# A change to a kernel

A Trainium2 kernel in raw Bass. Each change is traced through the code before it is run; then its result is given, and at the end why.

## The inputs

From the reference program:

~~~python
kernel_name = 'mk_decoder_postln_d1_seqx_r4_eae3f8'
~~~

The reference program's inputs, by name, type and shape:

~~~text
x: float32 [64, 128, 256]
ctx_768: float32 [64, 128, 192]
L0_attn_time_decay: float32 [256]
L0_attn_time_first: float32 [256]
L0_attn_Wk: float32 [256, 256]
L0_attn_Wv: float32 [256, 256]
L0_attn_Wr: float32 [256, 256]
L0_attn_Wo: float32 [256, 256]
L0_attn_ln_gamma: float32 [256]
L0_attn_ln_beta: float32 [256]
L0_xattn_Wq: float32 [256, 512]
L0_xattn_Wk: float32 [192, 512]
L0_xattn_Wv: float32 [192, 512]
L0_xattn_Wout: float32 [512, 256]
L0_xattn_bout: float32 [256]
L0_ffn_group_centroids: float32 [8, 256]
L0_ffn_expert_centroids: float32 [32, 256]
L0_ffn_bias: float32 [32]
L0_ffn_wg: float32 [32, 256, 512]
L0_ffn_wu: float32 [32, 256, 512]
L0_ffn_wd: float32 [32, 512, 256]
L0_ffn_sg: float32 [256, 512]
L0_ffn_su: float32 [256, 512]
L0_ffn_sd: float32 [512, 256]
~~~

## The kernel

This version passes the check below. Parts that the changes do not touch are left out, as marked.

~~~python
from contextlib import ExitStack
import concourse.bass as bass
from concourse import mybir
F32 = mybir.dt.float32
F32R = mybir.dt.float32r
I32 = mybir.dt.int32
U32 = mybir.dt.uint32
ALU = mybir.AluOpType
ACT = mybir.ActivationFunctionType
AX = mybir.AxisListType
P = 128
B, T, D = 64, 128, 256
TG = 4
NG = B // TG
GW = TG * T
GX = TG * D
DC = D // P
# ... lines 18 to 22 left out
HC = HID // P
E, G, K = 32, 8, 4
# ... lines 25 to 34 stand in the diff
EPS = 1e-5
SCALE = DH ** -0.5
NEG = 1e9
def rows(x, g, j=0, n=TG):
    return x[:, bass.ds(g * GX + j * D, n * D)]
def grouped(ap, n=TG):
    return ap.rearrange("p (t d) -> p t d", t=n)
def apart(eng, past):
    eng.sem_inc(past, 1)
ONE = 1
DMA = 16
def begin(eng, *counts, dma=()):
    for c in counts:
        eng.sem_inc(c, ONE)
    for c in dma:
        eng.sem_inc(c, DMA)
class Parts:
    def __init__(self, nc, ctx, tag):
        self.nc, self.ctx, self.tag = nc, ctx, tag
    def sb(self, name, shape, dt=F32):
        return self.ctx.enter_context(self.nc.sbuf_tensor(self.tag + name, shape, dt))
    def bank(self, name):
        return self.ctx.enter_context(self.nc.psum_tensor(self.tag + name, [P, 512], F32))
    def sem(self, name):
        return self.ctx.enter_context(self.nc.semaphore(self.tag + name))
def setup_stage(nc, k, dram):
    with ExitStack() as ctx:
        p = Parts(nc, ctx, "c_")
        td, tf = p.sb("td", [P, DC]), p.sb("tf", [P, DC])
        zero, ones = p.sb("zero", [P, T]), p.sb("ones", [P, T])
# ... lines 65 to 71 left out
        iot, squared = p.sem("iot"), p.sem("squared")
        with nc.Block() as block:
# ... lines 74 to 84 left out
            def _(pool):
# ... lines 86 to 92 left out
                pool.affine_select(out=k.ident[:], in_=k.ident[:], compare_op=ALU.not_equal, fill=1.0, base=0,
                                   pattern=[[-1, P]], channel_multiplier=1).then_inc(ident, 1)
                pool.affine_select(out=k.before[:], in_=k.before[:], compare_op=ALU.is_gt, fill=0.0, base=0,
                                   pattern=[[1, P]], channel_multiplier=-1).then_inc(tri, 1)
                first = k.keep[:].rearrange("p (b t) -> p b t", b=TG)[:, :, 0:1]
# ... lines 98 to 104 stand in the diff
            def _(act):
# ... lines 106 to 109 left out
            def _(dve):
                dve.memset(zero[:], 0.0).then_inc(table, 1)
# ... lines 112 to 149 left out
        run, y = p.sb("run", [P, DC, GW]), p.sb("y", [P, DC, GW])
# ... lines 151 to 158 left out
        w_in, x_in = p.sem("w_in"), p.sem("x_in")
        stat_rdy, mv_rdy, ve_rdy, rs_rdy, off_rdy = (p.sem(n) for n in ("stat", "mv", "ve", "rs", "off"))
        xn_rdy, t_done, xnt_rdy = p.sem("xn"), p.sem("t_done"), p.sem("xnt")
# ... lines 162 to 165 left out
        def at_least(g, n):
            return not isinstance(g, int) or g >= n
# ... lines 168 to 286 left out
                def rstd(g, mv_s, used, ve_s, rs_s, off_s, mv_t, ve_t, nm_t, rs_t, off_t):
                    if at_least(g, 1):
                        pool.wait_ge(used, ONE + g)
                    pool.wait_ge(mv_s, ONE + g + 1)
                    apart(pool, k.past_pool)
                    pool.tensor_scalar(ve_t[:], mv_t[:, :, 1], EPS, None, ALU.add).then_inc(ve_s, 1)
                    pool.tensor_scalar(nm_t[:], mv_t[:, :, 0], -1.0, None, ALU.mult).then_inc(ve_s, 1)
                    pool.wait_ge(ve_s, ONE + 2 * (g + 1))
                    pool.tensor_tensor(rs_t[:], ve_t[:], k.mhalf[:], ALU.pow).then_inc(rs_s, 1)
                    pool.wait_ge(rs_s, ONE + g + 1)
                    pool.tensor_tensor(off_t[:], nm_t[:], rs_t[:], ALU.mult).then_inc(off_s, 1)
# ... lines 298 to 385 left out
class Plan:
    def __init__(self, k, p):
# ... lines 388 to 404 stand in the diff
            ins.then_inc(self.step, 1)
            dve.wait_ge(self.step, done[0])
# ... lines 407 to 409 left out
        for s in range(1, NSET):
            then(dve.tensor_scalar(more[:], taken[:], float(s * SETW), None, ALU.is_gt))
            then(dve.tensor_tensor(n_items[:], n_items[:], more[:], ALU.add))
# ... lines 413 to 434 stand in the diff
        sp.wait_ge(self.plan_in, 32)
def attention_stage(nc, k, dram):
    with ExitStack() as ctx:
# ... lines 438 to 440 left out
        xs, xt = p.sb("xs", [P, TG, D]), p.sb("xt", [P, DC, GW])
# ... lines 442 to 455 left out
        zero = p.sb("zero", [P, D])
# ... lines 457 to 464 left out
        dif, ex = p.sb("dif", [P, TG, K]), p.sb("ex", [P, TG, K])
        esum, er = p.sb("esum", [P, TG]), p.sb("er", [P, TG])
        hot, hit = p.sb("hot", [P, TG, K, E]), p.sb("hit", [P, TG, K, E])
        mask, sofar = p.sb("mask", [P, TG, E]), p.sb("sofar", [P, TG, E])
# ... lines 469 to 478 stand in the diff
        bank_v, bank_o = p.bank("v"), p.bank("o")
        w_in, wo_in = p.sem("w_in"), p.sem("wo_in")
        c_in = [p.sem(f"c_in{i}") for i in range(2)]
        a_done, a_out = ([p.sem(f"{n}{i}") for i in range(2)] for n in ("a_done", "a_out"))
        s_done, nb_rdy, e_rdy = p.sem("s_done"), p.sem("nb"), p.sem("e")
        rden_rdy, n_rdy, t_done, t_out = p.sem("rden"), p.sem("n"), p.sem("t_done"), p.sem("t_out")
        v_done, ot_rdy, o_done, h_rdy = p.sem("v_done"), p.sem("ot"), p.sem("o_done"), p.sem("h")
        xb_rdy, stat_rdy, mv_rdy, ve_rdy = p.sem("xb"), p.sem("stat"), p.sem("mv"), p.sem("ve")
        rs_rdy, x2_rdy, x2_out, xs_rdy = p.sem("rs"), p.sem("x2"), p.sem("x2_out"), p.sem("xs")
        rxs_rdy, nms_rdy, nrm_rdy, ex_rdy = p.sem("rxs"), p.sem("nms"), p.sem("nrm"), p.sem("ex")
        step, mask_rdy, slot_rdy, dif_rdy = p.sem("step"), p.sem("mask"), p.sem("slot"), p.sem("dif")
        scattered, tok_rdy = p.sem("scattered"), p.sem("tok")
        COUNTED = K + TG
        blank_rdy, blanked, half_rdy = p.sem("blank_rdy"), p.sem("blanked"), p.sem("half_rdy")
        INVERTED, GROUPED, CHOSEN, STEPS = 2, 11, 15, 23
        plan = Plan(k, p)
# ... lines 495 to 505 left out
        def whole(h):
# ... lines 507 to 512 left out
        def upto(h, kind, m):
# ... lines 514 to 517 left out
        def groups(eng, slot):
            for b in range(TG):
                slot(0, 0, b)
            def two(i):
                for par in (1, 0):
                    g = 2 * i + (1 if par else 2)
                    for b in range(TG):
                        slot(g, par, b)
            two(0)
            with eng.Fori(1, (NG - 2) // 2) as i:
                two(i)
            for b in range(TG):
                slot(NG - 1, 1, b)
# ... lines 531 to 534 left out
        with nc.Block() as block:
            @block.sync
            def _(sp):
                begin(sp, dma=(w_in, wo_in, *c_in, x2_out, filled, blanked))
                sp.dma_start(wq[:], dram["wq"].rearrange("(c p) n -> p c n", p=P)).then_inc(w_in, 16)
                sp.dma_start(wk[:], dram["wxk"].rearrange("(c p) n -> p c n", p=CC)).then_inc(w_in, 16)
                sp.dma_start(ct[0][:], ctx_d[:, :, 0:GW]).then_inc(c_in[0], 16)
                sp.dma_start(wv[:], dram["wxv"].rearrange("(c p) n -> p c n", p=CC)).then_inc(w_in, 16)
# ... lines 543 to 560 stand in the diff
                        for n in range(2):
                            sp.wait_ge(a_done[n], ONE + before(g + 1, n))
                            apart(sp, k.past_sp)
                        sp.dma_start(ct[par][:], ctx_d[:, :, bass.ds((g + 2) * GW, GW)]).then_inc(c_in[par], 16)
# ... lines 565 to 567 left out
                with sp.Fori(2, (NG - 2) // 2) as i:
                    turnover(i)
# ... lines 570 to 577 stand in the diff
                begin(pe, *a_done, s_done, t_done, v_done, o_done)
                def fill(g, par, b, f):
                    for kind, m, i in jobs(g, b, f):
                        out = bank_a[i]
                        pe.wait_ge(a_out[i], ONE + before(g, i) + upto(g, kind, m) - 1)
# ... lines 583 to 716 left out
                def normed(g):
                    act.wait_ge(nms_rdy, ONE + g + 1)
                    for j in range(TG):
                        last = act.activation(rows(k.x, g, j, 1), rows(k.x, g, j, 1), ACT.Identity,
                                              bias=off[:, j:j + 1], scale=rs[:, j:j + 1])
                    last.then_inc(x2_rdy, 1)
# ... lines 723 to 746 left out
            def _(pool):
                pool.memset(zero[:], 0.0).then_inc(zero_rdy, 1)
                begin(pool, xs_rdy, xb_rdy, ve_rdy, rs_rdy, rxs_rdy, nms_rdy, nrm_rdy, tok_rdy, mask_rdy)
# ... lines 750 to 757 stand in the diff
                def stage(g):
                    pool.tensor_copy(xs[:], grouped(rows(k.x, g))).then_inc(xs_rdy, 1)
                    pool.tensor_tensor(grouped(rows(k.x, g)), grouped(rows(k.x, g)),
                                       k.bout[:, None, :].to_broadcast([P, TG, D]), ALU.add).then_inc(xb_rdy, 1)
                def rstd(g, first=False):
                    pool.wait_ge(mv_rdy, ONE + g + 1)
                    apart(pool, k.past_pool)
                    pool.tensor_scalar(ve[:], mv[:, :, 1], EPS, None, ALU.add).then_inc(ve_rdy, 1)
                    pool.tensor_scalar(nms[:], mv[:, :, 0], -1.0, None, ALU.mult).then_inc(ve_rdy, 1)
                    pool.tensor_scalar(dvar[:], mv[:, :, 1], float(D), None, ALU.mult).then_inc(ve_rdy, 1)
                    pool.wait_ge(ve_rdy, ONE + 3 * (g + 1))
                    if not first:
                        pool.wait_ge(x2_rdy, ONE + g)
                    pool.tensor_tensor(rs[:], ve[:], k.mhalf[:], ALU.pow).then_inc(rs_rdy, 1)
                    pool.wait_ge(rs_rdy, ONE + g + 1)
                    pool.tensor_tensor(off[:], nms[:], rs[:], ALU.mult).then_inc(nms_rdy, 1)
# ... lines 774 to 787 left out
                def counted(r):
# ... lines 789 to 801 left out
                    apart(pool, k.past_pool)
                def scatter(r, batches, paced):
                    for j in batches:
# ... lines 805 to 811 stand in the diff
                        elif paced:
                            pool.wait_ge(t_done, ONE + 2 * (TG * (r + 3) + 2))
                        apart(pool, k.past_pool)
# ... lines 815 to 827 stand in the diff
                        for i in range(2):
                            pool.wait_ge(a_done[i], ONE + before(g + 1, i) + upto(g + 1, "t", i))
                        apart(pool, k.past_pool)
# ... lines 831 to 858 left out
            def _(dve):
# ... lines 860 to 917 left out
                def place(r):
                    then = Steps(r, CHOSEN)
                    h = r + 3
                    dve.wait_ge(a_out[0], ONE + before(h, 0) + upto(h, "rp", 0))
                    then(dve.tensor_scalar(base[:], esel[:], float(ES), None, ALU.mult))
                    dve.wait_ge(ex_rdy, ONE + r + 1)
# ... lines 924 to 930 stand in the diff
                    then(dve.tensor_tensor(far[:], far[:], pos[:], ALU.add))
                    dve.tensor_tensor(slot_i[:], far[:], base[:], ALU.add).then_inc(slot_rdy, 1)
                    assert then.done == STEPS, then.done
# ... lines 934 to 1019 left out
def split_product(pe, out, chunks):
    last = None
    for n, ((lh, ll), (rh, rl)) in enumerate(chunks):
        for t, (a, b) in enumerate(((lh, rh), (lh, rl), (ll, rh))):
            last = pe.matmul(out, a, b, start=(n == 0 and t == 0), stop=(n == len(chunks) - 1 and t == 2))
    return last
def expert_stage(nc, k, dram):
    with ExitStack() as ctx:
        p = Parts(nc, ctx, "e_")
        raw_g = [p.sb(f"raw_g{i}", [P, DC, HID]) for i in range(2)]
        raw_u = [p.sb(f"raw_u{i}", [P, DC, HID]) for i in range(2)]
        raw_d = [p.sb(f"raw_d{i}", [P, HC, D]) for i in range(2)]
# ... lines 1032 to 1039 stand in the diff
        hid = [p.sb(f"hid{i}", [P, SETW]) for i in range(2)]
        ht = [[p.sb(f"ht{i}{h}", [P, HC, SETW], F32R) for h in "hl"] for i in range(2)]
        out = [p.sb(f"out{i}", [RT, TI, D]) for i in range(2)]
        bank_t = [p.bank(f"t{i}") for i in range(2)]
        bank_g = [p.bank(f"g{i}") for i in range(2)]
        bank_u = [p.bank(f"u{i}") for i in range(2)]
# ... lines 1046 to 1052 stand in the diff
        wh_rdy, wl_rdy, out_rdy = p.sem("wh"), p.sem("wl"), p.sem("out")
# ... lines 1054 to 1060 stand in the diff
        PIECES = [(raw_g, wg, 0), (raw_g, wg, 1), (raw_u, wu, 0), (raw_u, wu, 1)]
        assert len(PIECES) == HC == 4 and DC == 2
        def at_least(w, n):
            return not isinstance(w, int) or w >= n
        def items_of(eng):
            return eng.value_load(k.plan[0:1, 2:3], min_val=1, max_val=E * NSET)
        def rounds(eng, first, again):
# ... lines 1068 to 1072 left out
            more = eng.value_load(k.plan[0:1, 3:4], min_val=0, max_val=E * NSET - 1) // 2
            return more + 1, more * 2 + 1
        with nc.Block() as block:
            @block.sync
            def _(sp):
# ... lines 1078 to 1099 left out
                def load_down(w, a):
                    e = expert(w)
# ... lines 1102 to 1130 stand in the diff
                                          (dest_in[a], used)):
                        sp.wait_ge(landed, DMA + 16 * times)
                        apart(sp, k.past_sp)
            @block.gpsimd
            def _(pool):
# ... lines 1136 to 1145 left out
                def down_low(w, par):
                    if at_least(w, 2):
                        pool.wait_ge(d_done, ONE + NP * (w - 1))
                    for m in range(HC):
# ... lines 1150 to 1169 stand in the diff
                    gather(1, 1, 0)
                    item(0, 0, 0)
                    item(1, 1, 0)
                def again(i):
# ... lines 1174 to 1189 stand in the diff
                def turn(w, a, i):
                    pe.wait_ge(x_in[a], 16 * TI * (i + 1))
# ... lines 1192 to 1198 left out
                def up(w, a):
                    pe.wait_ge(xl_rdy, ONE + DC * (w + 1))
                    pe.wait_ge(wl_rdy, ONE + HC * (w + 1))
                    for m in range(HC):
                        job = HC * w + m
                        for wt, bank, used, done in ((wg, bank_g, sg_rdy, g_done), (wu, bank_u, hid_rdy, u_done)):
                            if at_least(job, 2):
                                pe.wait_ge(used, ONE + job - 1)
# ... lines 1207 to 1210 left out
                def down(w, a):
# ... lines 1212 to 1222 stand in the diff
                def first():
# ... lines 1224 to 1236 left out
                used, last = rounds(pe, first, again)
                down(last, 1)
            @block.scalar
            def _(act):
# ... lines 1241 to 1265 left out
                def item(w, a, i):
                    for m in range(HC):
                        job = HC * w + m
                        act.wait_ge(g_done, ONE + job + 1)
                        if at_least(job, 2):
                            act.wait_ge(hid_rdy, ONE + job - 1)
                        act.activation(sg[m % 2][:], bank_g[m % 2][:, 0:SETW], ACT.Silu).then_inc(sg_rdy, 1)
                        weights_high(w + 1, 1 - a, i + a, m)
                        if m:
                            hidden_high(w, a, m - 1)
                    hidden_high(w, a, HC - 1)
                    turned(w + 1)
                    down_high(w, a, i)
# ... lines 1279 to 1284 left out
                def again(i):
                    item(2 * i, 0, i)
                    item(2 * i + 1, 1, i)
                rounds(act, first, again)
# ... lines 1289 to 1295 stand in the diff
                    dve.tensor_tensor(parts[par][1][:, c, :], raw[par][:, c, :], parts[par][0][:, c, :].bitcast(F32),
                                      ALU.subtract).then_inc(wl_rdy, 1)
# ... lines 1298 to 1306 left out
                def item(w, a):
                    for m in range(HC):
                        job = HC * w + m
                        dve.wait_ge(sg_rdy, ONE + job + 1)
                        dve.wait_ge(u_done, ONE + job + 1)
                        if at_least(job, 2):
                            dve.wait_ge(hl_rdy, ONE + job - 1)
                        dve.tensor_tensor(hid[m % 2][:], sg[m % 2][:], bank_u[m % 2][:, 0:SETW], ALU.mult)\
                           .then_inc(hid_rdy, 1)
                        weights_low(w + 1, 1 - a, m)
                        if m:
                            hidden_low(w, a, m - 1)
                    hidden_low(w, a, HC - 1)
                    turned(w + 1)
                def gated(w, a, i):
                    dve.wait_ge(dest_in[a], DMA + 16 * (i + 1))
                    gate = dest[a][:].bitcast(F32)
# ... lines 1324 to 1331 stand in the diff
                    turned(0)
                    item(0, 0)
# ... lines 1334 to 1340 left out
                used, last = rounds(dve, first, again)
                gated(last, 1, used - 1)
def combine_stage(nc, k, dram):
    with ExitStack() as ctx:
        p = Parts(nc, ctx, "f_")
# ... lines 1346 to 1351 stand in the diff
        stat, mv = p.sb("stat", [P, TG, 6]), p.sb("mv", [P, TG, 2])
        ve, rs = p.sb("ve", [P, TG]), p.sb("rs", [P, TG])
        bank_t = [p.bank(f"t{i}") for i in range(2)]
        bank_g = [p.bank(f"g{i}") for i in range(2)]
# ... lines 1356 to 1369 stand in the diff
            group(0, 0, 0)
            group(1, 1, 0)
            with eng.Fori(1, NG // 2 - 1) as i:
                group(2 * i, 0, i)
                group(2 * i + 1, 1, i)
            group(NG - 2, 0, NG // 2 - 1)
            group(NG - 1, 1, NG // 2 - 1)
        def is_last(g):
            return isinstance(g, int) and g == NG - 1
# ... lines 1379 to 1423 stand in the diff
                def turn(g, a, i):
                    pe.wait_ge(xs_in[a], DMA + 16 * (i + 1))
# ... lines 1426 to 1453 left out
                def group(g, a, i):
                    up(g)
                    if not is_last(g):
                        turn(g + 1, 1 - a, i + a)
                    if at_least(g, 1):
                        down(g - 1, 1 - a)
# ... lines 1460 to 1464 left out
            def _(act):
# ... lines 1466 to 1476 left out
                def group(g, a, i):
                    for m in range(HC):
                        job = HC * g + m
                        act.wait_ge(g_done, ONE + job + 1)
                        if at_least(job, 2):
                            act.wait_ge(hid_rdy, ONE + job - 1)
                        act.activation(sg[m % 2][:], bank_g[m % 2][:], ACT.Silu).then_inc(sg_rdy, 1)
                        if m:
                            hidden_high(g, a, m - 1)
                    hidden_high(g, a, HC - 1)
                    if not is_last(g):
                        turned(g + 1)
# ... lines 1489 to 1494 left out
            def _(dve):
# ... lines 1496 to 1501 left out
                def hidden_low(g, a, m):
                    dve.wait_ge(hh_rdy, ONE + HC * g + m + 1)
# ... lines 1504 to 1510 stand in the diff
                        dve.wait_ge(d_done, ONE + 2 * g + h + 1)
                        dve.tensor_tensor(res[a][:, 2 * h:2 * h + 2, :],
                                          bank_d[h][:].rearrange("p (t d) -> p t d", t=2),
                                          acc[a][:, 2 * h:2 * h + 2, :], ALU.add).then_inc(sum_rdy, 1)
                def moments(g, a):
                    dve.wait_ge(sum_rdy, ONE + 2 * (g + 1))
# ... lines 1517 to 1526 left out
                def normed(g, a):
                    dve.wait_ge(rs_rdy, ONE + g + 1)
                    for j in range(TG):
                        last = dve.tensor_scalar(res[a][:, j, :], res[a][:, j, :], mv[:, j, 0:1], rs[:, j:j + 1],
                                                 ALU.subtract, ALU.mult)
                    last.then_inc(res_rdy, 1)
                def group(g, a, i):
                    for m in range(HC):
                        job = HC * g + m
                        dve.wait_ge(sg_rdy, ONE + job + 1)
                        dve.wait_ge(u_done, ONE + job + 1)
                        if at_least(job, 2):
                            dve.wait_ge(hl_rdy, ONE + job - 1)
                        dve.tensor_tensor(hid[m % 2][:], sg[m % 2][:], bank_u[m % 2][:], ALU.mult).then_inc(hid_rdy, 1)
                        if m:
# ... lines 1542 to 1554 stand in the diff
                       .then_inc(xl_rdy, 1)
                for i, w in enumerate((wg, wu, wd)):
                    dve.wait_ge(wh_rdy, i + 1)
                    dve.tensor_tensor(w[1][:], raw[i][:], w[0][:].bitcast(F32), ALU.subtract).then_inc(wl_rdy, 1)
# ... lines 1559 to 1566 left out
def build(nc, dram):
    with ExitStack() as ctx:
        def sb(name, shape, dt=F32):
            return ctx.enter_context(nc.sbuf_tensor(name, shape, dt))
        k = Kept()
        k.ident, k.before, k.ones = sb("ident", [P, P]), sb("before", [P, P]), sb("ones", [P, P])
        k.mhalf = sb("mhalf", [P, TG])
        k.td, k.tf, k.gam, k.bet = (sb(n, [P, DC]) for n in ("td", "tf", "gam", "bet"))
        k.decay, k.keep = sb("decay", [P, DC, T]), sb("keep", [P, GW])
# ... lines 1576 to 1588 stand in the diff
            attention_stage(nc, k, dram)
# ... lines 1590 to 1614 left out
~~~

## The check

Each version is built for the chip and then run in the instruction-level simulator with its race detector on. The run must end, and the outputs must be finite and agree with the reference within bounds. A version can fail by a data race, a semaphore race, a deadlock, NaN or inf, wrong values, a read of memory that it has not written, or a refusal by the build. The simulator fills memory that was never written with NaN and refuses most reads of bytes that still belong to an earlier tile. The race detector takes semaphore waits and drains, with what follows from them, as order. Queue order serves between TensorE's matmuls and transposes, except in the row-tile case below; on another engine it does not order a compute instruction's write after an earlier compute instruction's read, whatever the distance. It also counts as data races, when nothing orders them, two engines on one PSUM bank and 32-partition quadrant, reads included; two matmuls from different row tiles of one tiling mode into one bank and quadrant; and two Pool instructions in which different Q7 cores both read or both write the same 16 partitions, the cores being counted from each operand's start partition. A wait on an engine's compute instruction covers its earlier compute instructions. Most reads of SBUF or PSUM bytes last written under another tensor's name are refused, padding included.

## Change 1, to the kernel above

~~~diff
--- before.py
+++ after.py
@@ -25,10 +25,11 @@
 EG = E // G
 NTOP = G // 2
 CAP = int(B * T / E * K * 1.25)
-TI, RT = 4, 112
+TI, RT = 2, 128
 SETW = TI * RT
 NSET = -(-CAP // SETW)
 ES = NSET * SETW
+PARTS = -(-(E * NSET + 3) // P)
 SLOTS = E * ES
 FAR = 4 * SLOTS
 BLANKS = max(n for n in range(1, P + 1) if (E * NSET + 1) % n == 0)
@@ -98,7 +99,6 @@
                 pool.memset(first, 0.0).then_inc(tri, 1)
                 pool.iota(k.iota_e[:], pattern=[[1, E]], base=0, channel_multiplier=0,
                           allow_small_or_imprecise_dtypes=True).then_inc(iot, 1)
-                pool.iota(k.tok[:], pattern=[[T, TG]], base=0, channel_multiplier=1).then_inc(iot, 1)
                 pool.wait_ge(cent, 1)
                 pool.tensor_tensor(nrm[:, 1:2], nrm[:, 0:1], half[0:G + E, :], ALU.pow).then_inc(root, 1)
             @block.scalar
@@ -388,17 +388,18 @@
         self.k = k
         self.taken, self.n_items, self.more = (p.sb(n, [P, E]) for n in ("taken", "n_items", "more"))
         self.ones, self.upto, self.whole = (p.sb(n, [P, E]) for n in ("p_ones", "upto", "whole"))
-        self.item, self.col, self.col_i = p.sb("item", [P, 1]), p.sb("col", [P, 4]), p.sb("col_i", [P, 4], I32)
+        self.item, self.col = p.sb("item", [P, PARTS]), p.sb("col", [P, PARTS, 4])
+        self.col_i = p.sb("col_i", [P, PARTS, 4], I32)
         self.item_rdy, self.total, self.step, self.listed, self.plan_in = \
             (p.sem(n) for n in ("item_rdy", "total", "plan_step", "listed", "plan_in"))
     def totals(self, pe, bank):
         pe.matmul(bank[:, 0:E], self.k.ones[:], self.k.count[:], start=True, stop=True).then_inc(self.total, 1)
     def numbers(self, pool):
-        pool.iota(self.item[:], pattern=[[0, 1]], base=0, channel_multiplier=1,
+        pool.iota(self.item[:], pattern=[[P, PARTS]], base=0, channel_multiplier=1,
                   allow_small_or_imprecise_dtypes=True).then_inc(self.item_rdy, 1)
     def make(self, dve, bank):
         taken, n_items, more, ones = self.taken, self.n_items, self.more, self.ones
-        upto, whole, item, col, col_i = self.upto, self.whole, self.item, self.col, self.col_i
+        upto, whole, item = self.upto, self.whole, self.item
         done = [0]
         def then(ins):
             done[0] += 1
@@ -413,22 +414,24 @@
         then(dve.memset(ones[:], 1.0))
         then(dve.tensor_tensor_scan(upto[:], ones[:], n_items[:], 0.0, ALU.mult, ALU.add))
         dve.wait_ge(self.item_rdy, 1)
-        then(dve.tensor_scalar(whole[:], upto[:], item[:, 0:1], None, ALU.is_le))
-        then(dve.tensor_reduce(col[:, 0:1], whole[:], AX.X, ALU.add))
-        then(dve.tensor_tensor(more[:], n_items[:], whole[:], ALU.mult))
-        then(dve.tensor_reduce(col[:, 1:2], more[:], AX.X, ALU.add))
-        then(dve.tensor_tensor(col[:, 2:3], item[:], col[:, 1:2], ALU.subtract))
-        then(dve.tensor_scalar(col[:, 2:3], col[:, 2:3], float(SETW), None, ALU.mult))
-        then(dve.tensor_scalar(col[:, 3:4], col[:, 0:1], float(ES), None, ALU.mult))
-        then(dve.tensor_tensor(col[:, 3:4], col[:, 3:4], col[:, 2:3], ALU.add))
-        then(dve.tensor_scalar(col_i[:, 0:1], col[:, 3:4], float(SLOTS), None, ALU.min))
-        then(dve.tensor_scalar(col_i[:, 1:2], col[:, 0:1], float(E - 1), None, ALU.min))
-        then(dve.tensor_copy(col_i[:, 2:3], upto[:, E - 1:E]))
-        dve.tensor_scalar(col_i[:, 3:4], upto[:, E - 1:E], -1.0, None, ALU.add).then_inc(self.listed, 1)
+        for part in range(PARTS):
+            col, col_i = self.col[:, part, :], self.col_i[:, part, :]
+            then(dve.tensor_scalar(whole[:], upto[:], item[:, part:part + 1], None, ALU.is_le))
+            then(dve.tensor_reduce(col[:, 0:1], whole[:], AX.X, ALU.add))
+            then(dve.tensor_tensor(more[:], n_items[:], whole[:], ALU.mult))
+            then(dve.tensor_reduce(col[:, 1:2], more[:], AX.X, ALU.add))
+            then(dve.tensor_tensor(col[:, 2:3], item[:, part:part + 1], col[:, 1:2], ALU.subtract))
+            then(dve.tensor_scalar(col[:, 2:3], col[:, 2:3], float(SETW), None, ALU.mult))
+            then(dve.tensor_scalar(col[:, 3:4], col[:, 0:1], float(ES), None, ALU.mult))
+            then(dve.tensor_tensor(col[:, 3:4], col[:, 3:4], col[:, 2:3], ALU.add))
+            then(dve.tensor_scalar(col_i[:, 0:1], col[:, 3:4], float(SLOTS), None, ALU.min))
+            then(dve.tensor_scalar(col_i[:, 1:2], col[:, 0:1], float(E - 1), None, ALU.min))
+            then(dve.tensor_copy(col_i[:, 2:3], upto[:, E - 1:E]))
+            dve.tensor_scalar(col_i[:, 3:4], upto[:, E - 1:E], -1.0, None, ALU.add).then_inc(self.listed, 1)
     def deliver(self, sp):
         k = self.k
-        sp.wait_ge(self.listed, 1)
-        sp.dma_start(k.plan_d, self.col_i[:]).then_inc(self.plan_in, 16)
+        sp.wait_ge(self.listed, PARTS)
+        sp.dma_start(k.plan_d.rearrange("(h p) f -> p h f", p=P), self.col_i[:]).then_inc(self.plan_in, 16)
         sp.wait_ge(self.plan_in, 16)
         sp.dma_start(k.plan[:], k.plan_d.rearrange("w f -> (w f)").rearrange("(a n) -> a n", a=1))\
           .then_inc(self.plan_in, 16)
@@ -469,10 +472,10 @@
         pos, kept = p.sb("pos", [P, TG, K]), p.sb("kept", [P, TG, K])
         base = p.sb("base", [P, TG, K])
         far, slot_i = p.sb("far", [P, TG, K]), p.sb("slot_i", [P, TG, K], I32)
-        pair = p.sb("pair", [P, TG, K, 2], I32)
-        pair_gate = pair[:].bitcast(F32)[:, :, :, 1]
-        blank = p.sb("blank", [BLANKS, SETW, 2], I32)
-        zero_rdy, filled, pair_rdy = p.sem("zero_rdy"), p.sem("filled"), p.sem("pair")
+        entry = p.sb("entry", [P, TG, K, 3], I32)
+        entry_gate = entry[:].bitcast(F32)[:, :, :, 2]
+        blank = p.sb("blank", [BLANKS, SETW, 3], I32)
+        zero_rdy, filled, entry_rdy = p.sem("zero_rdy"), p.sem("filled"), p.sem("entry")
         bank_a = [p.bank(f"a{i}") for i in range(2)]
         bank_s = [p.bank(f"s{i}") for i in range(2)]
         bank_t = [p.bank(f"t{i}") for i in range(2)]
@@ -543,18 +546,18 @@
                 sp.dma_start(wo[:], dram["wout"].rearrange("(c p) n -> p c n", p=P)).then_inc(wo_in, 16)
                 sp.dma_start(ct[1][:], ctx_d[:, :, GW:2 * GW]).then_inc(c_in[1], 16)
                 spare = zero[0:RT, None, :].to_broadcast([RT, TI, D])
-                sp.wait_ge(blank_rdy, 2)
+                sp.wait_ge(blank_rdy, 3)
                 sp.dma_start(k.slot_tok.rearrange("(p m n) a -> p m (n a)", p=BLANKS, n=SETW),
                              blank[:].rearrange("p n a -> p (n a)")[:, None, :]
-                             .to_broadcast([BLANKS, (E * NSET + 1) // BLANKS, 2 * SETW])).then_inc(blanked, 16)
+                             .to_broadcast([BLANKS, (E * NSET + 1) // BLANKS, 3 * SETW])).then_inc(blanked, 16)
                 sp.wait_ge(zero_rdy, 1)
-                for d in (k.x2_d, k.acc_d):
-                    sp.dma_start(d[B * T:B * T + SETW, :].rearrange("(p n) d -> p n d", n=TI), spare).then_inc(filled, 16)
+                sp.dma_start(k.x2_d[B * T:B * T + SETW, :].rearrange("(p n) d -> p n d", n=TI), spare).then_inc(filled, 16)
                 def store(g):
+                    sp.dma_start(k.part_d[bass.ds(g * GW * K, GW * K), :].rearrange("(p n) d -> p n d", p=P),
+                                 zero[:, None, :].to_broadcast([P, GW * K // P, D])).then_inc(filled, 16)
                     sp.wait_ge(x2_rdy, ONE + g + 1)
-                    for d in (k.x2_d, k.acc_d):
-                        sp.dma_start(d[bass.ds(g * GW, GW), :].rearrange("(b t) d -> t b d", b=TG),
-                                     grouped(rows(k.x, g))).then_inc(x2_out, 16)
+                    sp.dma_start(k.x2_d[bass.ds(g * GW, GW), :].rearrange("(b t) d -> t b d", b=TG),
+                                 grouped(rows(k.x, g))).then_inc(x2_out, 16)
                 def turnover(i):
                     for par in range(2):
                         g = 2 * i + par
@@ -570,8 +573,8 @@
                 store(NG - 2)
                 store(NG - 1)
                 plan.deliver(sp)
-                sp.wait_ge(x2_out, DMA + 32 * NG)
-                sp.wait_ge(filled, DMA + 32)
+                sp.wait_ge(x2_out, DMA + 16 * NG)
+                sp.wait_ge(filled, DMA + 16 * (NG + 1))
                 sp.wait_ge(blanked, DMA + 16)
             @block.tensor
             def _(pe):
@@ -750,8 +753,10 @@
                 pool.memset(blank[:], 0).then_inc(blank_rdy, 1)
                 pool.wait_ge(blank_rdy, 1)
                 pool.iota(blank[:, :, 0], pattern=[[1, SETW]], base=B * T, channel_multiplier=0).then_inc(blank_rdy, 1)
-                apart(pool, k.past_pool)
-                pool.tensor_copy(pair[:, :, :, 0], k.tok[:, :, None].to_broadcast([P, TG, K])).then_inc(pair_rdy, 1)
+                pool.iota(blank[:, :, 1], pattern=[[1, SETW]], base=B * T * K, channel_multiplier=0).then_inc(blank_rdy, 1)
+                pool.iota(entry[:, :, :, 0], pattern=[[T, TG], [0, K]], base=0, channel_multiplier=1).then_inc(entry_rdy, 1)
+                pool.iota(entry[:, :, :, 1], pattern=[[K * T, TG], [1, K]], base=0, channel_multiplier=K)\
+                    .then_inc(entry_rdy, 1)
                 pool.memset(r_half[:], 0.5).then_inc(half_rdy, 1)
                 plan.numbers(pool)
                 pool.wait_ge(half_rdy, 1)
@@ -805,7 +810,7 @@
                         if j == 0:
                             pool.wait_ge(slot_rdy, ONE + r + 1)
                             pool.wait_ge(tok_rdy, ONE + r)
-                            pool.wait_ge(pair_rdy, 1)
+                            pool.wait_ge(entry_rdy, 2)
                             pool.wait_ge(blanked, DMA + 16)
                         elif paced and j < 3:
                             pool.wait_ge(v_done, ONE + TG * (r + 2) + 3 + j)
@@ -815,13 +820,14 @@
                         for q in range(K):
                             pool.indirect_dma_start(
                                 k.slot_tok, bass.IndirectOffsetOnAxis(ap=slot_i[:, j, q:q + 1], axis=0),
-                                pair[:, j, q, :], None, bounds_check=SLOTS - 1, oob_is_err=False)\
+                                entry[:, j, q, :], None, bounds_check=SLOTS - 1, oob_is_err=False)\
                                 .then_inc(scattered, 16)
                     if TG - 1 in batches:
                         pool.wait_ge(scattered, 16 * TG * K * (r + 1))
                         apart(pool, k.past_pool)
-                        pool.tensor_scalar(pair[:, :, :, 0], pair[:, :, :, 0], float(GW), None, ALU.add)\
-                            .then_inc(tok_rdy, 1)
+                        for n, step_by in enumerate((GW, GW * K)):
+                            last = pool.tensor_scalar(entry[:, :, :, n], entry[:, :, :, n], float(step_by), None, ALU.add)
+                        last.then_inc(tok_rdy, 1)
                 def around(g):
                     after = not isinstance(g, int)
                     if after or g + 2 < NG:
@@ -924,7 +930,7 @@
                     then(dve.tensor_reduce(esum[:], ex[:], AX.X, ALU.add))
                     then(dve.reciprocal(er[:], esum[:]))
                     dve.wait_ge(tok_rdy, ONE + r)
-                    then(dve.tensor_tensor(pair_gate, ex[:], er[:, :, None].to_broadcast([P, TG, K]), ALU.mult))
+                    then(dve.tensor_tensor(entry_gate, ex[:], er[:, :, None].to_broadcast([P, TG, K]), ALU.mult))
                     then(dve.tensor_reduce(pos[:], hit[:], AX.X, ALU.add))
                     then(dve.tensor_scalar(kept[:], pos[:], float(CAP), None, ALU.is_lt))
                     then(dve.tensor_scalar(far[:], kept[:], -1.0, -float(FAR), ALU.add, ALU.mult))
@@ -1032,8 +1038,8 @@
         wg = [[p.sb(f"wg{i}{h}", [P, DC, HID], F32R) for h in "hl"] for i in range(2)]
         wu = [[p.sb(f"wu{i}{h}", [P, DC, HID], F32R) for h in "hl"] for i in range(2)]
         wd = [[p.sb(f"wd{i}{h}", [P, HC, D], F32R) for h in "hl"] for i in range(2)]
-        tok = [p.sb(f"tok{i}", [RT, TI, 2], I32) for i in range(2)]
-        dest = [p.sb(f"dest{i}", [RT, TI, 2], I32) for i in range(2)]
+        tok = [p.sb(f"tok{i}", [RT, TI, 3], I32) for i in range(2)]
+        dest = [p.sb(f"dest{i}", [RT, TI, 3], I32) for i in range(2)]
         xg = [p.sb(f"xg{i}", [RT, TI, D]) for i in range(2)]
         xt = [p.sb(f"xt{h}", [P, DC, SETW], F32R) for h in "hl"]
         sg = [p.sb(f"sg{i}", [P, SETW]) for i in range(2)]
@@ -1046,7 +1052,7 @@
         bank_d = [p.bank(f"d{i}") for i in range(2)]
         g_in, u_in, d_in, tok_in, x_in, dest_in = ([p.sem(f"{n}{i}") for i in range(2)]
                                                    for n in ("g_in", "u_in", "d_in", "tok_in", "x_in", "dest_in"))
-        added = p.sem("added")
+        put = [p.sem(f"put{i}") for i in range(2)]
         t_done, xh_rdy, xl_rdy = p.sem("t_done"), p.sem("xh"), p.sem("xl")
         g_done, u_done, d_done = p.sem("g_done"), p.sem("u_done"), p.sem("d_done")
         sg_rdy, hid_rdy, hh_rdy, hl_rdy = p.sem("sg"), p.sem("hid"), p.sem("hh"), p.sem("hl")
@@ -1054,7 +1060,8 @@
         dh_rdy, dl_rdy = p.sem("dh"), p.sem("dl")
         ROUNDS = E * NSET // 2
         NP = TI // 2
-        OUT = ONE + 2 * TI
+        assert NP == 1
+        OUT = ONE + 3 * TI
         gate_d = dram["eg"].rearrange("e (c p) n -> p e c n", p=P)
         up_d = dram["eu"].rearrange("e (c p) n -> p e c n", p=P)
         down_d = dram["ed"].rearrange("e (c p) n -> p e c n", p=P)
@@ -1102,29 +1109,29 @@
                     if at_least(w, 2):
                         sp.wait_ge(dl_rdy, ONE + HC * (w - 1))
                     sp.dma_start(raw_d[a][:], one(down_d, e)).then_inc(d_in[a], 16)
-                def load_dest(w, a):
+                def load_dest(w, a, i):
                     start = slots(w)
-                    if at_least(w, 2):
-                        sp.wait_ge(added, 16 * TI * (w - 1))
+                    if at_least(i, 1):
+                        sp.wait_ge(put[a], 16 * TI * i)
                         apart(sp, k.past_sp)
                     sp.dma_start(dest[a][:], k.slot_tok[bass.ds(start, SETW), :].rearrange("(p n) a -> p n a", n=TI))\
                         .then_inc(dest_in[a], 16)
-                def item(w, a):
+                def item(w, a, i):
                     load_tok(w + 2, a)
                     load_up(w + 2, a)
                     load_down(w + 1, 1 - a)
-                    load_dest(w, a)
+                    load_dest(w, a, i)
                 def first():
                     load_tok(0, 0)
                     load_up(0, 0)
                     load_down(0, 0)
                     load_tok(1, 1)
                     load_up(1, 1)
-                    item(0, 0)
-                    item(1, 1)
+                    item(0, 0, 0)
+                    item(1, 1, 0)
                 def again(i):
-                    item(2 * i, 0)
-                    item(2 * i + 1, 1)
+                    item(2 * i, 0, i)
+                    item(2 * i + 1, 1, i)
                 used, last = rounds(sp, first, again)
                 for a in range(2):
                     for landed, times in ((g_in[a], used + 1), (u_in[a], used + 1), (d_in[a], used + 1 - a),
@@ -1150,20 +1157,16 @@
                         pool.wait_ge(dh_rdy, ONE + HC * w + m + 1)
                         pool.tensor_tensor(wd[par][1][:, m, :], raw_d[par][:, m, :], wd[par][0][:, m, :].bitcast(F32),
                                            ALU.subtract).then_inc(dl_rdy, 1)
-                def add_rows(w, a):
+                def put_rows(w, a):
                     pool.wait_ge(out_rdy, OUT + TI * (w + 1))
                     apart(pool, k.past_pool)
                     for n in range(TI):
-                        pool.indirect_dma_start(k.acc_d, bass.IndirectOffsetOnAxis(ap=dest[a][:, n, 0:1], axis=0),
-                                                out[a][:, n, :], None, compute_op=ALU.add).then_inc(added, 16)
+                        pool.indirect_dma_start(k.part_d, bass.IndirectOffsetOnAxis(ap=dest[a][:, n, 1:2], axis=0),
+                                                out[a][:, n, :], None).then_inc(put[a], 16)
                 def item(w, a, i):
                     gather(w + 2, a, i + 1)
                     if at_least(w, 2):
-                        pool.wait_ge(u_done, ONE + HC * w + 2)
-                        apart(pool, k.past_pool)
-                        pool.wait_ge(dest_in[1 - a], DMA + 16 * (i + a))
-                        apart(pool, k.past_pool)
-                        add_rows(w - 2, a)
+                        put_rows(w - 2, a)
                     down_low(w, a)
                 def first():
                     gather(0, 0, 0)
@@ -1174,16 +1177,13 @@
                     item(2 * i, 0, i)
                     item(2 * i + 1, 1, i)
                 used, last = rounds(pool, first, again)
-                pool.wait_ge(dest_in[1], DMA + 16 * used)
-                apart(pool, k.past_pool)
-                add_rows(last - 1, 0)
-                pool.wait_ge(added, 16 * TI * last)
-                apart(pool, k.past_pool)
-                add_rows(last, 1)
+                put_rows(last - 1, 0)
+                put_rows(last, 1)
                 pool.wait_ge(x_in[1], 16 * TI * (used + 1))
                 apart(pool, k.past_pool)
-                pool.wait_ge(added, 16 * TI * (last + 1))
-                apart(pool, k.past_pool)
+                for a in range(2):
+                    pool.wait_ge(put[a], 16 * TI * used)
+                    apart(pool, k.past_pool)
             @block.tensor
             def _(pe):
                 begin(pe, t_done, g_done, u_done, d_done)
@@ -1212,11 +1212,11 @@
                     pe.wait_ge(hl_rdy, ONE + HC * (w + 1))
                     pe.wait_ge(dl_rdy, ONE + HC * (w + 1))
                     for h in range(NP):
-                        if at_least(w, 1):
-                            pe.wait_ge(out_rdy, OUT + TI * (w - 1) + 2 * h + 2)
+                        if at_least(w, 2):
+                            pe.wait_ge(out_rdy, OUT + TI * (w - 2) + 2 * h + 2)
                         for t in (2 * h, 2 * h + 1):
                             rows_ = slice(t * RT, (t + 1) * RT)
-                            last = split_product(pe, bank_d[h][0:RT, (t % 2) * D:(t % 2 + 1) * D],
+                            last = split_product(pe, bank_d[a][0:RT, (t % 2) * D:(t % 2 + 1) * D],
                                                  [((ht[a][0][:, c, rows_], ht[a][1][:, c, rows_]),
                                                    (wd[a][0][:, c, :], wd[a][1][:, c, :])) for c in range(HC)])
                         last.then_inc(d_done, 1)
@@ -1289,7 +1289,7 @@
             @block.vector
             def _(dve):
                 begin(dve, xl_rdy, hid_rdy, hl_rdy, wl_rdy, out_rdy)
-                dve.sem_inc(out_rdy, 2 * TI)
+                dve.sem_inc(out_rdy, 3 * TI)
                 def weights_low(w, par, m):
                     raw, parts, c = PIECES[m]
                     dve.wait_ge(wh_rdy, ONE + HC * w + m + 1)
@@ -1324,8 +1324,8 @@
                     for n in range(TI):
                         if n % 2 == 0:
                             dve.wait_ge(d_done, ONE + NP * w + n // 2 + 1)
-                        dve.tensor_scalar(out[a][:, n, :], bank_d[n // 2][0:RT, (n % 2) * D:(n % 2 + 1) * D],
-                                          gate[:, n, 1:2], None, ALU.mult).then_inc(out_rdy, 1)
+                        dve.tensor_scalar(out[a][:, n, :], bank_d[a][0:RT, (n % 2) * D:(n % 2 + 1) * D],
+                                          gate[:, n, 2:3], None, ALU.mult).then_inc(out_rdy, 1)
                 def first():
                     for m in range(HC):
                         weights_low(0, 0, m)
@@ -1346,6 +1346,8 @@
         raw = [p.sb("raw_g", [P, DC, HID]), p.sb("raw_u", [P, DC, HID]), p.sb("raw_d", [P, HC, D])]
         wg, wu, wd = ([p.sb(f"w{n}{h}", raw[i].shape, F32R) for h in "hl"] for i, n in enumerate("gud"))
         xs, acc, res = ([p.sb(f"{n}{i}", [P, TG, D]) for i in range(2)] for n in ("xs", "acc", "res"))
+        part = [p.sb(f"part{i}", [P, TG, K, D]) for i in range(2)]
+        both = p.sb("both", [P, TG, D])
         xt = [p.sb(f"xt{h}", [P, DC, GW], F32R) for h in "hl"]
         sg, hid = ([p.sb(f"{n}{i}", [P, GW]) for i in range(2)] for n in ("sg", "hid"))
         ht = [[p.sb(f"ht{i}{h}", [P, HC, GW], F32R) for h in "hl"] for i in range(2)]
@@ -1356,14 +1358,16 @@
         bank_u = [p.bank(f"u{i}") for i in range(2)]
         bank_d = [p.bank(f"d{i}") for i in range(2)]
         w_in = p.sem("w_in")
-        xs_in, acc_in, stored = ([p.sem(f"{n}{i}") for i in range(2)] for n in ("xs_in", "acc_in", "stored"))
+        xs_in, part_in, stored = ([p.sem(f"{n}{i}") for i in range(2)] for n in ("xs_in", "part_in", "stored"))
+        acc_rdy = p.sem("acc")
         wh_rdy, wl_rdy, xl_rdy, hh_rdy, hl_rdy = (p.sem(n) for n in ("wh", "wl", "xl", "hh", "hl"))
         t_done, xh_rdy, g_done, u_done = p.sem("t_done"), p.sem("xh"), p.sem("g_done"), p.sem("u_done")
         sg_rdy, hid_rdy, d_done, sum_rdy = p.sem("sg"), p.sem("h"), p.sem("d_done"), p.sem("sum")
         stat_rdy, mv_rdy, ve_rdy = p.sem("stat"), p.sem("mv"), p.sem("ve")
         rs_rdy, res_rdy = p.sem("rs"), p.sem("res")
         out_d = dram["out"].rearrange("b t d -> t b d")
-        x2_rows, acc_rows = (d[0:B * T, :].rearrange("(b t) d -> t b d", t=T) for d in (k.x2_d, k.acc_d))
+        x2_rows = k.x2_d[0:B * T, :].rearrange("(b t) d -> t b d", t=T)
+        part_rows = k.part_d[0:B * T * K, :].rearrange("(b t q) d -> t b (q d)", t=T, q=K)
         def at_least(g, n):
             return not isinstance(g, int) or g >= n
         def groups(eng, group):
@@ -1379,45 +1383,64 @@
         with nc.Block() as block:
             @block.sync
             def _(sp):
-                begin(sp, dma=(w_in, *xs_in, *acc_in, *stored,))
+                begin(sp, dma=(w_in, *xs_in, *part_in, *stored,))
                 def fetch(g, a):
                     sp.dma_start(xs[a][:], x2_rows[:, bass.ds(g * TG, TG), :]).then_inc(xs_in[a], 16)
-                def fetch_acc(g, a):
-                    sp.dma_start(acc[a][:], acc_rows[:, bass.ds(g * TG, TG), :]).then_inc(acc_in[a], 16)
+                def fetch_part(g, a):
+                    sp.dma_start(part[a][:].rearrange("p t q d -> p t (q d)"),
+                                 part_rows[:, bass.ds(g * TG, TG), :]).then_inc(part_in[a], 16)
                 def store(g, a):
                     sp.wait_ge(res_rdy, ONE + g + 1)
                     sp.dma_start(out_d[:, bass.ds(g * TG, TG), :], res[a][:]).then_inc(stored[a], 16)
+                def group(g, a, i):
+                    if at_least(g, 2):
+                        store(g - 2, a)
+                    if not isinstance(g, int) or g + 2 < NG:
+                        sp.wait_ge(acc_rdy, ONE + 4 * (g + 1))
+                        apart(sp, k.past_sp)
+                        fetch(g + 2, a)
+                        fetch_part(g + 2, a)
                 fetch(0, 0)
                 for w, name in zip(raw, ("sg", "su", "sd")):
                     sp.dma_start(w[:], dram[name].rearrange("(c p) n -> p c n", p=P)).then_inc(w_in, 16)
                 fetch(1, 1)
-                fetch_acc(0, 0)
-                fetch_acc(1, 1)
-                with sp.Fori(0, NG // 2 - 1) as i:
-                    for a in range(2):
-                        g = 2 * i + a
-                        sp.wait_ge(t_done, ONE + DC * (g + 1))
-                        apart(sp, k.past_sp)
-                        fetch(g + 2, a)
-                        sp.wait_ge(sum_rdy, ONE + 2 * (g + 1))
-                        apart(sp, k.past_sp)
-                        fetch_acc(g + 2, a)
-                        store(g, a)
+                fetch_part(0, 0)
+                fetch_part(1, 1)
+                groups(sp, group)
                 store(NG - 2, 0)
                 store(NG - 1, 1)
                 for a in range(2):
                     sp.wait_ge(stored[a], DMA + 16 * (NG // 2))
             @block.gpsimd
             def _(pool):
-                begin(pool, ve_rdy, rs_rdy)
+                begin(pool, ve_rdy, rs_rdy, acc_rdy)
                 def rstd(g):
                     pool.wait_ge(mv_rdy, ONE + g + 1)
                     apart(pool, k.past_pool)
                     pool.tensor_scalar(ve[:], mv[:, :, 1], EPS, None, ALU.add).then_inc(ve_rdy, 1)
                     pool.wait_ge(ve_rdy, ONE + g + 1)
                     pool.tensor_tensor(rs[:], ve[:], k.mhalf[:], ALU.pow).then_inc(rs_rdy, 1)
-                with pool.Fori(0, NG) as g:
-                    rstd(g)
+                def parts(g, a, i):
+                    pool.wait_ge(part_in[a], DMA + 16 * (i + 1))
+                    pool.wait_ge(xs_in[a], DMA + 16 * (i + 1))
+                    pool.wait_ge(t_done, ONE + DC * (g + 1))
+                    if at_least(g, 2):
+                        pool.wait_ge(sum_rdy, ONE + 2 * (g - 1))
+                    apart(pool, k.past_pool)
+                    to = acc[a]
+                    for n, (out, x, y) in enumerate(((to, part[a][:, :, 0, :], part[a][:, :, 1, :]),
+                                                     (both, part[a][:, :, 2, :], part[a][:, :, 3, :]),
+                                                     (to, to[:], both[:]), (to, to[:], xs[a][:]))):
+                        if n >= 2:
+                            pool.wait_ge(acc_rdy, ONE + 4 * g + n)
+                        pool.tensor_tensor(out[:], x, y, ALU.add).then_inc(acc_rdy, 1)
+                def group(g, a, i):
+                    if at_least(g, 2):
+                        rstd(g - 2)
+                    parts(g, a, i)
+                groups(pool, group)
+                rstd(NG - 2)
+                rstd(NG - 1)
             @block.tensor
             def _(pe):
                 begin(pe, t_done, g_done, u_done, d_done)
@@ -1504,7 +1527,7 @@
                     dve.tensor_tensor(ht[a][1][:, m, :], hid[m % 2][:], ht[a][0][:, m, :].bitcast(F32), ALU.subtract)\
                        .then_inc(hl_rdy, 1)
                 def summed(g, a, i):
-                    dve.wait_ge(acc_in[a], DMA + 16 * (i + 1))
+                    dve.wait_ge(acc_rdy, ONE + 4 * (g + 1))
                     if at_least(i, 1):
                         dve.wait_ge(stored[a], DMA + 16 * i)
                     for h in range(2):
@@ -1542,13 +1565,13 @@
                             hidden_low(g, a, m - 1)
                         if m == 0 and at_least(g, 2):
                             moments(g - 2, a)
-                        if m == 2 and at_least(g, 2):
-                            normed(g - 2, a)
                     hidden_low(g, a, HC - 1)
                     if not is_last(g):
                         turned(g + 1)
                     if at_least(g, 1):
                         summed(g - 1, 1 - a, i - 1 + a)
+                    if at_least(g, 2):
+                        normed(g - 2, a)
                 for c in range(DC):
                     dve.wait_ge(xh_rdy, ONE + c + 1)
                     dve.tensor_tensor(xt[1][:, c, :], bank_t[c][:], xt[0][:, c, :].bitcast(F32), ALU.subtract)\
@@ -1576,13 +1599,13 @@
         k.wkv_in = sb("wkv_in", [P, DC, GW + 1])
         k.bout, k.ebias = sb("bout", [P, D]), sb("ebias", [P, E])
         k.cent, k.iota_e = sb("cent", [P, DC, G + E]), sb("iota_e", [P, E])
-        k.tok, k.count = sb("tok", [P, TG], I32), sb("count", [P, E])
+        k.count = sb("count", [P, E])
         k.past_dve, k.past_pool, k.past_sp = (ctx.enter_context(nc.semaphore(f"past_{n}")) for n in ("dve", "pool", "sp"))
         k.x2_d = nc.dram_tensor("x2_rows", [B * T + SETW, D], F32).ap()
-        k.acc_d = nc.dram_tensor("sum_rows", [B * T + SETW, D], F32).ap()
-        k.plan = sb("plan", [1, 4 * P], I32)
-        k.plan_d = nc.dram_tensor("item_list", [P, 4], I32).ap()
-        k.slot_tok = nc.dram_tensor("slot_token", [SLOTS + SETW, 2], I32).ap()
+        k.part_d = nc.dram_tensor("part_rows", [B * T * K + SETW, D], F32).ap()
+        k.plan = sb("plan", [1, 4 * P * PARTS], I32)
+        k.plan_d = nc.dram_tensor("item_list", [P * PARTS, 4], I32).ap()
+        k.slot_tok = nc.dram_tensor("slot_token", [SLOTS + SETW, 3], I32).ap()
         setup_stage(nc, k, dram)
         with nc.sbuf_tensor("x", [P, B * D], F32) as k.x:
             mixer_stage(nc, k, dram)
~~~

### Trace

1. The hunks, in order.
- Constants: TI, RT = 2, 128. With CAP = 1280: SETW 256, NSET 5, ES 1280, E*NSET 160, PARTS = ceil(163/128) = 2, SLOTS 40960, BLANKS 23 (161 = 7*23).
- Setup: the `k.tok` iota and its increment of `iot` are removed.
- Plan: `item` is [P,2], `col` and `col_i` are [P,2,4]; the list is built in a loop over `part`; `deliver` waits `listed` >= 2.
- Attention: `pair` becomes `entry` (token, part row, gate); `blank` has 3 words; `blank_rdy` wait 3, `entry_rdy` wait 2; `store` zero-fills `part_d` on `filled`; new final counts; two stepping instructions before `tok_rdy`.
- Expert: `added` becomes `put[a]`; plain scatter into `part_d`; NP 1; `bank_d[a]`; OUT = ONE + 3*TI; Pool waits on `u_done`, `dest_in`, `added` are removed.
- Combine: `part`, `both`, `acc_rdy`; Pool sums the parts; `normed` moves to the end of `group`.
- Build: `part_d`, larger `plan`, `plan_d`, `slot_tok`.

2. Setup. Does a wait on `iot` expect two increments? Any such wait would stand in left-out lines; nothing printed waits on it.

3. Plan loop. Each `then` waits for its own instruction. Part 1 first writes `whole`; part 0's last reader of `whole`, `tensor_tensor(more[:], n_items[:], whole[:])`, was waited on. `more` is rewritten after the waited `tensor_reduce`. The one unwaited instruction writes `col_i[:, 3:4]` of part 0 and reads `upto`, which part 1 only reads. `listed` has one producer and reaches 2. The DRAM view `(h p) f -> p h f` puts item h*128+p on row h*128+p, as the iota `[[P, PARTS]]` numbers it; 256 rows cover 163.

4. `blank` and `entry`. The memset is waited (`blank_rdy` 1); the two iotas write words 0 and 1, and SP waits 3, the total. The DMA covers 23*7*256 = 41216 = SLOTS + SETW rows. Blank part rows run from B*T*K = 32768 to 33023, inside `part_d`. Entry word 0 is j*128+p, word 1 is j*512+4p+q = 4*token+q; steps 512 and 2048 keep that. The first stepping follows `entry_rdy` >= 2 and `scattered` at its total so far. `tok_rdy` on the second instruction covers the first.

5. `filled`. One spare fill plus 16 stores gives DMA + 16*17, which is the wait; `x2_out` gets 16 stores, DMA + 16*NG. Each fill writes 2048 rows as 128*16, after `zero_rdy`. The spare rows of `part_d` are unfilled, but `part_rows` stops at B*T*K.

6. Expert counts. `out_rdy` starts at 1 + 6 = 7 = OUT. `gated(w)` adds 2, so OUT + 2(w+1) marks its end. `down(w)` writes `bank_d[a]`, last read by `gated(w-2)`; the wait is OUT + 2(w-2) + 2: w=2 gives 9 (gated(0) done), w=5 gives 15 (gated(3) done). `gated(w)` waits `d_done` >= ONE + w + 1. The bank holds 2*256 = 512 columns.

7. Removed `dest_in` waits on Pool. `put_rows(w)` waits for `gated(w)`, which itself waited `dest_in[a]` for item w; that chain orders the offset read. `load_dest(w, a, i)` waits `put[a]` >= 32*i: w=2 needs the two scatters of item 0, w=3 those of item 1. Pool issues `put_rows(w-2)` in `item(w)` after `gather(w+2)`, whose tokens SP loads before `load_dest(w)`. No cycle forms. The final `32*used` equals the items per parity.

8. Overwrite of `out[a]`. `gated(w)` waits `dest_in[a]`, whose load was issued after `put[a]` reached 32*i, so the scatters of item w-2 have finished reading `out[a]`.

9. Do two scatters write the same `part_d` rows unordered? Real rows 4*token+q are unique per slot, and within an item the blank rows 32768+n differ. Across items they repeat: any two partly filled items write the same spare rows. The old code ordered them: Pool waited `dest_in[1 - a]` for item w-1 before `add_rows(w-2)`, and `load_dest(w-1)` had waited `added` >= 16*TI*(w-2), all items up to w-3; the tail had `wait_ge(added, 16 * TI * last)`. All three waits are removed. Now `put_rows(w)` follows `gated(w)`, hence `put[a]` of item w-2. Is `put_rows(w-1)` covered? Its completion is first waited by `load_dest(w+1)`, then `gated(w+1)`. Pool's waits between are `dl`/`dh` work and `gather(w+2)`; `load_tok(w+2)` comes in SP's `item(w)`, before `load_dest(w+1)` in `item(w+1)`.

10. One more path: `put_rows(w)` is issued in Pool's `item(w+2)`, after `gather(w+4)`. `load_tok(w+4)` is in SP's `item(w+2)`, after `load_dest(w+1)` and its wait on `put[1-a]` for item w-1. If `gather` waits `tok_in` for item w+4 before reading the offsets (lines left out), step 9's gap closes inside the loop: w=1 in `item(3)` follows `load_tok(5)`, after `load_dest(2)` waited item 0's scatters.

11. The tail has no such path. `put_rows(last - 1, 0)` follows `item(last)`, whose `gather(last+2)` needed SP's `item(last)`, after `load_dest(last-1)` waited item last-3; `gated(last-1)` gives the same. Item last-2 was scattered in `item(last)` on `put[1]`, waited only by `load_dest(last)`, which `gated(last-1)` does not follow. Then `put_rows(last, 1)` waits only `out_rdy`; nothing waits `put[0]` for item last-1 until after it. The Trainium skill, "DMA: Bandwidth & Descriptors", states that two DMAs on one queue are not ordered. The pairs (last-2, last-1) and (last-1, last) are unordered. Item `last` is the final item of the last expert with tokens or, for an odd count, a padding item at `min(.., SLOTS)`, all blank. A final item with c tokens leaves positions c..255 blank. Mean load is 1024, four items; last-1 is wholly full when it belongs to the same expert. So with an even count the overlap needs the last expert with tokens to have one item, or last-2 and last-1 both partial; with an odd count item last-1 is that expert's tail and overlaps the padding item unless its load is a multiple of 256 or capped at 1280. The data decide.

12. Combine. `parts(g)`: `acc[a]` is rewritten after `sum_rdy` >= ONE + 2(g-1), summed(g-2). `both` at n=1 was read by group g-1's n=2, which that group's n=3 wait (4(g-1)+3) covered. SP refetches after `acc_rdy` >= ONE + 4(g+1), which follows `t_done`. Progress: DVE `group(g)` runs `moments(g-2)`, Pool runs `rstd(g-2)`, then `parts(g)`, needed by `summed(g)` in `group(g+1)`. `store(g-2)` needs `normed(g-2)`, and `summed(g)` waits for it later: no cycle. `mv` and `rs` are rewritten after `normed(g-2)` reads them: `moments(g-1)` writes `mv` on the same engine, after its wait on `sum_rdy` for `summed(g-1)`, issued before `normed(g-2)`. That wait does not cover `normed`. An intervening wait on `stat_rdy` inside `moments` would; those lines are left out. DVE's `hl_rdy` wait at m=0 is on job-2's `hidden_low`, also earlier than `normed`. The question stays open.

13. Combine's own tensors grow by 36 KiB per partition, after `k.x` is freed.

14. Weighing. Counts and progress close. The spare-row overlap in the tail is an unordered write pair when the item count is odd, about even odds, since capped routing may fill the tail. The `mv` reuse is a second possible race. The riskiest accesses are `put_rows(last, 1)` against `put_rows(last - 1, 0)`, with no printed line closing them. The forecast is a data race, narrowly above a pass.

Verdict before the run: it fails with a data race (chance of passing: 42 in 100).

### Result

The version failed with a data race.

~~~text
RaceCondition: Single-core race (core 0)
WRITE(part_rows) without proper synchronization with prior op WRITE(part_rows) that updates e_put0 to 1456, but this WRITE only waited on e_put0 >= 1440. Both are SDMA packets (numbered per (queue, engine) ring, over the whole run, in the order their producers registered them): prior is packet #624 on SWDGE queue 0 (qPoolDynamic) engine 0; current is packet #626 on SWDGE queue 0 (qPoolDynamic) engine 0: same ring (engine 0), but no packet from #624 up to (not including) #626 carries DMB or WB, and a bit on the later packet itself orders nothing before it. Remedy: DMB or WB on the earlier packe [cut]
Prior Instruction I-6395 :  PL DMACopy out=[dt.float32@part_rows_set:[[256, 33024], [1, 256]]] in=[dt.float32@e_out0_set:[[512, 128], [1, 256]], dt.int32@e_dest0_set+1:[[6, 128], [1, 1]], R[Pool_last_index_6393]] queue=qPoolDynamic mode=Copy oob_is_err=True cce_op=AluOpType.bypass single_packet=False ant_dge_precooked=False  update:S[e_put0]+=16
Current Instruction I-6409 :  PL DMACopy out=[dt.float32@part_rows_set:[[256, 33024], [1, 256]]] in=[dt.float32@e_out1_set:[[512, 128], [1, 256]], dt.int32@e_dest1_set+1:[[6, 128], [1, 1]], R[Pool_last_index_6407]] queue=qPoolDynamic mode=Copy oob_is_err=True cce_op=AluOpType.bypass single_packet=False ant_dge_precooked=False  update:S[e_put1]+=16
~~~

## Trying a fix

Step 11: `e_put0` 1456 = 32*45+16 marks `put_rows(last - 1, 0)`'s first scatter; `put_rows(last, 1)` knew only 1440, the even items before it. The cut remedy aside, each tail scatter needs the preceding item's complete count, (last-2, last-1) included.

~~~diff
--- before.py
+++ after.py
@@ -1178,5 +1178,9 @@
                     item(2 * i + 1, 1, i)
                 used, last = rounds(pool, first, again)
+                pool.wait_ge(put[1], 16 * TI * (used - 1))
+                apart(pool, k.past_pool)
                 put_rows(last - 1, 0)
+                pool.wait_ge(put[0], 16 * TI * used)
+                apart(pool, k.past_pool)
                 put_rows(last, 1)
                 pool.wait_ge(x_in[1], 16 * TI * (used + 1))
~~~

Here `used` is 46: the waits become `put[1]` >= 1440 and `put[0]` >= 1472, all scatters issued so far on each count. Later increments come after the waits, and Pool waits only on DMAs already issued, so no cycle forms. Inside the loop the order likely rests on `gather` waiting for `tok_in`. No space is added. The combine stage has not yet run; its moved `normed` and reused `mv` could hide a second race. A pass is favoured. Chance of passing: 71 in 100.

The patched version passed the check.

The run confirms that the tail waits remove the reported race, whose pair the wait on `put[0]` orders; the patched version was not run on a chip. They cure the fault by restoring completion order, and give up the overlap between tail scatters, even where their rows differ. The pair (last-2, last-1), which the wait on `put[1]` orders, was never reported, so the run does not show that this wait is needed. Inside the loop the order rests on left-out `gather` lines, as the forecast allowed. Giving items distinct spare rows is another place to mend; it takes the `blank` iota, the DMA that broadcasts each partition of `blank` over seven items, and a larger `part_d`.

## Why change 1 failed

A queue does not order two DMAs that write the same rows: the Trainium skill, "DMA: Bandwidth & Descriptors", leaves the kernel author a wait on the completion semaphore. Before the change `pool.wait_ge(added, 16 * TI * last)` was that wait in the tail.

Only the checker objects: `part_rows` in combine stops at `B * T * K`, so the raced rows are never read, and the patch changes no output value.

The trace in hindsight. Step 11 decided it, building on step 9's shared spare rows.

Step 11's "waited only by `load_dest(last)`" is false: the closing `pool.wait_ge(put[a], 16 * TI * used)` also covers item last-2, though after both tail scatters. The report shows that the tail items did overlap, but not the parity: last = 91 means 91 or 92 items. Step 14's "about even odds" was a guess.

Step 9 misnames the gather: between `put_rows(w-1)` and `put_rows(w)` Pool runs `gather(w+4)`, not `gather(w+2)`, as step 10 then has it. Steps 2, 10 and 12 rested on left-out lines. No in-loop race was reported, which fits step 10. The failing run reached the tail of the expert stage, so step 2's `iot` doubt caused no deadlock. The patched version leaves combine as change 1 made it and passed, so step 12's `mv` reuse does not fail the check.

To carry over. When waits between indirect scatters are removed because the real destination rows are unique, check the filler entries too: two scatters that write the same padding rows need something that orders them, such as a completion wait between them, direct or inherited, or separate rows. Check the loop's tail separately, since an order inherited from prefetches can end there.
